# Moving the dt·x product and the release of the dt work banks between the Scalar, Vector and GpSimd engines of the MoE + Mamba kernel

A Trainium2 kernel in raw Bass, reviewed for correctness before it was run.

## The reference

~~~python
import numpy as np
import jax
import jax.numpy as jnp
def _softmax(x, axis=-1):
    return jax.nn.softmax(x, axis=axis)
def _gelu(x):
    return jax.nn.gelu(x, approximate=True)
def _silu(x):
    return jax.nn.silu(x)
def _sigmoid(x):
    return jax.nn.sigmoid(x)
def _layernorm(x, axis=-1, eps=1e-05):
    m = jnp.mean(x, axis=axis, keepdims=True)
    v = jnp.var(x, axis=axis, keepdims=True)
    return (x - m) / jnp.sqrt(v + eps)
def _scatter_add(tgt, idx, src, axis=0):
    return tgt.at[idx].add(src)
def _segment_sum(src, seg, n):
    return jax.ops.segment_sum(src, seg, n)
kernel_name = 'mk_conv_seq_d2_conv_nchw192_r2_2932e1'
def setup_inputs(seed: int=0):
    np.random.seed(seed)
    _w = jnp.asarray
    def _rec_inputs():
        import jax
        import jax.numpy as jnp
        _gk = jax.random.key(seed)
        x = -0.0002221 + 1 * jax.random.normal(jax.random.fold_in(_gk, 1), (8, 96, 64, 64), jnp.float32)
        return x
    x = _rec_inputs()
    def _L0_conv_setup():
        import jax, jax.numpy as jnp
        import numpy as np
        B, C, H, W = (8, 96, 64, 64)
        E, HID, TOP_K = (4, 192, 2)
        key = jax.random.key(seed)
        ks = jax.random.split(key, 5)
        sn = lambda k, sh, sc: jax.random.normal(k, sh, jnp.float32) * sc
        return {'x': jax.random.normal(ks[0], (B, C, H, W), jnp.float32), 'router_w': sn(ks[1], (E, C), C ** (-0.5)), 'router_b': jnp.zeros((E,), jnp.float32), 'fc1_w': sn(ks[2], (E, HID, C), C ** (-0.5)), 'fc1_b': jnp.zeros((E, HID), jnp.float32), 'fc2_w': sn(ks[3], (E, C, HID), HID ** (-0.5)), 'fc2_b': jnp.zeros((E, C), jnp.float32), 'scale': jnp.array([0.1], jnp.float32)}
    _L0_conv_all = _L0_conv_setup()
    _L0_conv_in = {k: v for k, v in _L0_conv_all.items() if k in ('router_w', 'router_b', 'fc1_w', 'fc1_b', 'fc2_w', 'fc2_b', 'scale')}
    del _L0_conv_all
    def _L1_conv_setup():
        import jax, jax.numpy as jnp
        import numpy as np
        D_MODEL = 96
        D_STATE = 16
        D_CONV = 4
        EXPAND = 2
        D_INNER = EXPAND * D_MODEL
        DT_RANK = (D_MODEL + 15) // 16
        B_SZ, H_IMG, W_IMG = (4, 32, 32)
        LN_EPS = 1e-05
        def _mamba(x, W_in, conv_w, conv_b, W_xproj, W_dt, b_dt, A_log, D, W_out):
            Bb, L, _ = x.shape
            xz = x @ W_in
            xr, z = jnp.split(xz, 2, axis=-1)
            xc = jnp.transpose(xr, (0, 2, 1))
            xc = jax.lax.conv_general_dilated(xc, conv_w[:, None, :], (1,), [(D_CONV - 1, 0)], dimension_numbers=('NCH', 'OIH', 'NCH'), feature_group_count=D_INNER)
            xr = jax.nn.silu(jnp.transpose(xc + conv_b[None, :, None], (0, 2, 1)))
            dbl = xr @ W_xproj
            dt = jax.nn.softplus(dbl[..., :DT_RANK] @ W_dt + b_dt)
            Bm = dbl[..., DT_RANK:DT_RANK + D_STATE]
            Cm = dbl[..., DT_RANK + D_STATE:]
            A = -jnp.exp(A_log)
            def step(h, inp):
                dt_t, B_t, C_t, x_t = inp
                h = jnp.exp(dt_t[:, :, None] * A) * h + (dt_t * x_t)[:, :, None] * B_t[:, None, :]
                y_t = jnp.einsum('ben,bn->be', h, C_t)
                return (h, y_t)
            h0 = jnp.zeros((Bb, D_INNER, D_STATE), x.dtype)
            xs = (dt.transpose(1, 0, 2), Bm.transpose(1, 0, 2), Cm.transpose(1, 0, 2), xr.transpose(1, 0, 2))
            _, ys = jax.lax.scan(step, h0, xs)
            y = ys.transpose(1, 0, 2) + xr * D
            y = y * jax.nn.silu(z)
            return y @ W_out
        key = jax.random.key(seed)
        ks = jax.random.split(key, 8)
        s = lambda k, shape, sc: jax.random.normal(k, shape, jnp.float32) * sc
        dt_bias = float(np.log(np.expm1(0.01)))
        return {'x': jax.random.normal(ks[0], (B_SZ, D_MODEL, H_IMG, W_IMG), jnp.float32), 'gamma': jnp.ones((D_MODEL,), jnp.float32), 'beta': jnp.zeros((D_MODEL,), jnp.float32), 'W_in': s(ks[1], (D_MODEL, 2 * D_INNER), 0.05), 'conv_w': s(ks[2], (D_INNER, D_CONV), 0.3), 'conv_b': jnp.zeros((D_INNER,), jnp.float32), 'W_xproj': s(ks[3], (D_INNER, DT_RANK + 2 * D_STATE), 0.05), 'W_dt': s(ks[4], (DT_RANK, D_INNER), 0.1), 'b_dt': jnp.full((D_INNER,), dt_bias, jnp.float32), 'A_log': jnp.log(jnp.tile(jnp.arange(1, D_STATE + 1, dtype=jnp.float32), (D_INNER, 1))), 'D': jnp.ones((D_INNER,), jnp.float32), 'W_out': s(ks[5], (D_INNER, D_MODEL), 0.05)}
    _L1_conv_all = _L1_conv_setup()
    _L1_conv_in = {k: v for k, v in _L1_conv_all.items() if k in ('gamma', 'beta', 'W_in', 'conv_w', 'conv_b', 'W_xproj', 'W_dt', 'b_dt', 'A_log', 'D', 'W_out')}
    del _L1_conv_all
    return {'x': x, 'L0_conv_router_w': _L0_conv_in['router_w'], 'L0_conv_router_b': _L0_conv_in['router_b'], 'L0_conv_fc1_w': _L0_conv_in['fc1_w'], 'L0_conv_fc1_b': _L0_conv_in['fc1_b'], 'L0_conv_fc2_w': _L0_conv_in['fc2_w'], 'L0_conv_fc2_b': _L0_conv_in['fc2_b'], 'L0_conv_scale': _L0_conv_in['scale'], 'L1_conv_gamma': _L1_conv_in['gamma'], 'L1_conv_beta': _L1_conv_in['beta'], 'L1_conv_W_in': _L1_conv_in['W_in'], 'L1_conv_conv_w': _L1_conv_in['conv_w'], 'L1_conv_conv_b': _L1_conv_in['conv_b'], 'L1_conv_W_xproj': _L1_conv_in['W_xproj'], 'L1_conv_W_dt': _L1_conv_in['W_dt'], 'L1_conv_b_dt': _L1_conv_in['b_dt'], 'L1_conv_A_log': _L1_conv_in['A_log'], 'L1_conv_D': _L1_conv_in['D'], 'L1_conv_W_out': _L1_conv_in['W_out']}
def reference(x, L0_conv_router_w, L0_conv_router_b, L0_conv_fc1_w, L0_conv_fc1_b, L0_conv_fc2_w, L0_conv_fc2_b, L0_conv_scale, L1_conv_gamma, L1_conv_beta, L1_conv_W_in, L1_conv_conv_w, L1_conv_conv_b, L1_conv_W_xproj, L1_conv_W_dt, L1_conv_b_dt, L1_conv_A_log, L1_conv_D, L1_conv_W_out):
    import jax
    import jax.numpy as jnp
    def _L0_conv_ref(x, router_w, router_b, fc1_w, fc1_b, fc2_w, fc2_b, scale):
        import jax, jax.numpy as jnp
        import numpy as np
        B, C, H, W = (8, 96, 64, 64)
        E, HID, TOP_K = (4, 192, 2)
        b, c, h, w = x.shape
        e = router_w.shape[0]
        tokens = jnp.transpose(x, (0, 2, 3, 1)).reshape(b, h * w, c)
        logits = tokens @ router_w.T + router_b
        topv, topi = jax.lax.top_k(logits, TOP_K)
        wts = jax.nn.softmax(topv, axis=-1)
        gates = jnp.sum(jax.nn.one_hot(topi, e, dtype=tokens.dtype) * wts[..., None], axis=-2)
        out = jnp.zeros_like(tokens)
        for ei in range(e):
            hid = jax.nn.gelu(tokens @ fc1_w[ei].T + fc1_b[ei], approximate=False)
            y_e = hid @ fc2_w[ei].T + fc2_b[ei]
            out = out + gates[..., ei:ei + 1] * y_e
        out = jnp.transpose(out.reshape(b, h, w, c), (0, 3, 1, 2))
        return x + scale[0] * out
    def _L1_conv_ref(x, gamma, beta, W_in, conv_w, conv_b, W_xproj, W_dt, b_dt, A_log, D, W_out):
        import jax, jax.numpy as jnp
        import numpy as np
        D_MODEL = 96
        D_STATE = 16
        D_CONV = 4
        EXPAND = 2
        D_INNER = EXPAND * D_MODEL
        DT_RANK = (D_MODEL + 15) // 16
        B_SZ, H_IMG, W_IMG = (4, 32, 32)
        LN_EPS = 1e-05
        def _mamba(x, W_in, conv_w, conv_b, W_xproj, W_dt, b_dt, A_log, D, W_out):
            Bb, L, _ = x.shape
            xz = x @ W_in
            xr, z = jnp.split(xz, 2, axis=-1)
            xc = jnp.transpose(xr, (0, 2, 1))
            xc = jax.lax.conv_general_dilated(xc, conv_w[:, None, :], (1,), [(D_CONV - 1, 0)], dimension_numbers=('NCH', 'OIH', 'NCH'), feature_group_count=D_INNER)
            xr = jax.nn.silu(jnp.transpose(xc + conv_b[None, :, None], (0, 2, 1)))
            dbl = xr @ W_xproj
            dt = jax.nn.softplus(dbl[..., :DT_RANK] @ W_dt + b_dt)
            Bm = dbl[..., DT_RANK:DT_RANK + D_STATE]
            Cm = dbl[..., DT_RANK + D_STATE:]
            A = -jnp.exp(A_log)
            def step(h, inp):
                dt_t, B_t, C_t, x_t = inp
                h = jnp.exp(dt_t[:, :, None] * A) * h + (dt_t * x_t)[:, :, None] * B_t[:, None, :]
                y_t = jnp.einsum('ben,bn->be', h, C_t)
                return (h, y_t)
            h0 = jnp.zeros((Bb, D_INNER, D_STATE), x.dtype)
            xs = (dt.transpose(1, 0, 2), Bm.transpose(1, 0, 2), Cm.transpose(1, 0, 2), xr.transpose(1, 0, 2))
            _, ys = jax.lax.scan(step, h0, xs)
            y = ys.transpose(1, 0, 2) + xr * D
            y = y * jax.nn.silu(z)
            return y @ W_out
        Bb, C, Hh, Ww = x.shape
        x_flat = x.reshape(Bb, C, Hh * Ww).transpose(0, 2, 1)
        mu = x_flat.mean(-1, keepdims=True)
        var = ((x_flat - mu) ** 2).mean(-1, keepdims=True)
        x_norm = (x_flat - mu) * jax.lax.rsqrt(var + LN_EPS) * gamma + beta
        x_in = jnp.concatenate([x_norm, x_norm[:, ::-1]], axis=0)
        out2 = _mamba(x_in, W_in, conv_w, conv_b, W_xproj, W_dt, b_dt, A_log, D, W_out)
        out_fwd, out_rev = (out2[:Bb], out2[Bb:, ::-1])
        out = (out_fwd + out_rev) * 0.5 + x_flat
        return out.transpose(0, 2, 1).reshape(Bb, C, Hh, Ww)
    def _gn(v, G=32, eps=1e-05):
        B_, C_, H_, W_ = v.shape
        g = v.reshape(B_, G, C_ // G, H_, W_)
        m = jnp.mean(g, axis=(2, 3, 4), keepdims=True)
        s = jnp.var(g, axis=(2, 3, 4), keepdims=True)
        return ((g - m) / jnp.sqrt(s + eps)).reshape(v.shape)
    def _ln_c(v, eps=1e-06):
        m = jnp.mean(v, axis=1, keepdims=True)
        s = jnp.var(v, axis=1, keepdims=True)
        return (v - m) / jnp.sqrt(s + eps)
    def _ln_t(v, eps=1e-05):
        m = jnp.mean(v, axis=-1, keepdims=True)
        s = jnp.var(v, axis=-1, keepdims=True)
        return (v - m) / jnp.sqrt(s + eps)
    def _to_tokens(v):
        B_, C_, H_, W_ = v.shape
        return v.reshape(B_, C_, H_ * W_).transpose(0, 2, 1)
    def _from_tokens(t, like):
        B_, C_, H_, W_ = like.shape
        return t.transpose(0, 2, 1).reshape(B_, C_, H_, W_)
    x = _L0_conv_ref(x, L0_conv_router_w, L0_conv_router_b, L0_conv_fc1_w, L0_conv_fc1_b, L0_conv_fc2_w, L0_conv_fc2_b, L0_conv_scale)
    x = _L1_conv_ref(x, L1_conv_gamma, L1_conv_beta, L1_conv_W_in, L1_conv_conv_w, L1_conv_conv_b, L1_conv_W_xproj, L1_conv_W_dt, L1_conv_b_dt, L1_conv_A_log, L1_conv_D, L1_conv_W_out)
    return x
_drawn_inputs = setup_inputs
def setup_inputs(seed=0):
    import zlib
    import numpy as np
    out = dict(_drawn_inputs(seed))
    spreads = {'L0_conv_router_b': (0.0, 0.8),
     'L0_conv_fc1_b': (0.0, 0.8),
     'L0_conv_fc2_b': (0.0, 0.8),
     'L1_conv_gamma': (1.0, 0.6),
     'L1_conv_beta': (0.0, 0.8),
     'L1_conv_conv_b': (0.0, 0.783),
     'L1_conv_b_dt': (-4.600165843963623, 0.6),
     'L1_conv_D': (1.0, 0.6)}
    factors = {'L1_conv_W_xproj': 8.0, 'L1_conv_W_dt': 8.0, 'L1_conv_A_log': 8.0}
    for name, (base, spread) in spreads.items():
        noise = np.random.default_rng([zlib.crc32(name.encode()), seed]).standard_normal(out[name].shape)
        drawn = base * np.exp(spread * noise) if base else spread * noise
        out[name] = jnp.asarray(drawn.astype(out[name].dtype))
    for name, factor in factors.items():
        out[name] = (out[name] * factor).astype(out[name].dtype)
    return out
~~~

## The kernel before

This version passed the check below.

Parts that the change does not touch are left out, as marked.

~~~python
import concourse.bass as bass
from concourse import mybir
from contextlib import ExitStack
import numpy as np
IMGS, C, PIX = 8, 96, 4096
E, HID = 4, 192
DI, NST, RANK, TAPS = 192, 16, 6, 4
P = 128
CH = 512
NCH = PIX // CH
NT = DI * NST // P
HT = E * HID // P
GRP = 32
DR = DI - P
BLK = IMGS * PIX // P
WIN = CH + 2 * (TAPS - 1)
PADW = PIX + 2 * (TAPS - 1)
BODIES = 2 * NCH
LN_EPS = 1e-5
BATCH = 4
NB = NT // BATCH
QUADS = NST // 4
GROUPS = DI // GRP
LOW = 2
HIGH = NB - LOW
SLOTS = 5
RING = 3
LEAD = 2
BC = 2 * NST
# ... lines 30 to 35 left out
HIGH_SLOTS = ((0, 1, 2, 0), (1, 2, 0, 1))
# ... lines 37 to 64 left out
WB = 3
D_BANKS = [("D1", 1), ("D0", 2)]
# ... lines 67 to 81 left out
PRO_PIECE = ([("GT", 2)] + [(f"H{m}", m % 3) for m in range(HT)] + [(f"G{m}", 1 - m % 2) for m in range(HT)]
             + [("Y2", 2), ("MU", 2), ("VAR", 2)])
PRO_U = [("U0", 1), ("U1", 2)]
PRO_D = list(D_BANKS)
PRO_LAST = [("GT", 2)] + [(f"H{m}", m % 3) for m in range(HT)] + [(f"G{m}", 1 + m % 2) for m in range(HT)]
PRO = [count(PRO_PIECE, i) * (NCH - 1) + count(PRO_LAST, i) + 2 * count(PRO_U, i) + count(PRO_D, i) for i in range(WB)]
def prologue_uses():
    at = [count(PRO_PIECE, i) * (NCH - 1) for i in range(WB)]
    out = []
# ... lines 91 to 106 left out
PER_IMAGE = [sum(fills(run, i) for run in kinds()) for i in range(WB)]
# ... lines 108 to 138 left out
def moe_mamba(nc, A):
    f32, bf16 = mybir.dt.float32, mybir.dt.bfloat16
    ALU, ACT, AX = mybir.AluOpType, mybir.ActivationFunctionType, mybir.AxisListType
    ctx = ExitStack()
    with ctx:
        def sb(name, shape, dt=f32):
            return ctx.enter_context(nc.sbuf_tensor(name, shape, dt))
        def sem(name):
            return ctx.enter_context(nc.semaphore(name))
        def dram(name, shape):
            return nc.dram_tensor(name, shape, f32, kind="Internal").ap()
# ... lines 150 to 188 left out
        EPS = konst[:, 0:1]
# ... lines 190 to 199 left out
        S = sb("S", [P, 3, CH])
# ... lines 201 to 205 left out
        X = sb("X", [P, SLOTS, BATCH, CH])
# ... lines 207 to 214 left out
        ps = [ctx.enter_context(nc.psum_tensor(f"ps{i}", [P, CH], f32)) for i in range(8)]
# ... lines 216 to 221 left out
        s_xl = [sem("router_x_loaded0"), sem("router_x_loaded1")]
        s_rt = sem("router_logits")
        s_rc = sem("router_copied")
        s_gm = sem("gate_math")
        s_ge = sem("gate_exp")
        s_pad = sem("padding_stored")
        s_pr = [sem(f"work_bank{i}_ready") for i in range(WB)]
        s_pf = [sem(f"work_bank{i}_free") for i in range(WB)]
        s_sp = [sem("softplus_steps_high"), sem("softplus_steps_low")]
        s_dt = [sem("dt_high_ready"), sem("dt_low_ready")]
        s_dtx = [sem("dtx_high_ready"), sem("dtx_low_ready")]
        s_slo = sem("low_stored")
        s_shi = sem("high_stored")
        s_bc = sem("bc_copied")
        s_sbc = sem("bc_stored")
        s_lo = sem("low_replicated")
        s_hi = sem("high_replicated")
        s_b = sem("b_replicated")
        s_c = sem("c_replicated")
# ... lines 241 to 278 left out
        def _(sp):
# ... lines 280 to 282 left out
            loads = [
# ... lines 284 to 286 left out
                (wx[0][:, :], A["w_x"][0:P, :]), (wx[1][:, :], A["w_x"][P:DI, :]), (wxT[:, :], A["w_xT"]),
                (wdt[:, :], A["w_dt"]), (w_d[1][DR:DR + 1, 0:DI], A["b_dt"].rearrange("c o -> o c")),
                (araw[:, :], A["a_log"]), (dvec[0][:, :], A["d"][0:P, :]), (dvec[1][:, :], A["d"][P:DI, :]),
                (wo0[:, :], A["w_out"][0:P, :]), (wo1[:, :], A["w_out_low"]),
                (red[:, :], A["c_red"]), (ident[:, :], A["c_ident"]), (mean[:, :], A["c_mean"]), (mask[:, :], A["c_mask"]),
                (X[:, 0, 0, :], A["c_perm"]),
                (hid[0:3 * E, 1, :], A["c_gate"][:, 0:CH]), (hid[0:3 * E, 2, 0:HT * P - CH], A["c_gate"][:, CH:HT * P]),
                (scl[:, :], A["scale"].partition_broadcast(P)), (rb[:, :], A["router_b"].partition_broadcast(P)),
                (hi[0:C + 1, 0, 0:2, :].rearrange("p a t -> p (a t)")[:, 0:TAPS * DI], A["conv_w"].partition_broadcast(C + 1)),
            ]
            for credit in (s_x2s, s_xns, s_out, s_slo, s_sbc, *s_ys):
                sp.sem_inc(credit, 16)
            sp.sem_inc(s_shi, 32)
            for out, src in loads:
                sp.dma_start(out, src).then_inc(s_ld, 16)
            assert len(loads) == N_LOADS
            with sp.Fori(0, IMGS) as i:
                for half in range(2):
                    wait_alone(s_rt, i * 2 + half + 1)
                    for k in range(4 * half, 4 * half + 4):
                        sp.dma_start(bR[0:C, k // 4, k % 4, :], A["x"][bass.ds(i, 1), :, k * CH:(k + 1) * CH].rearrange("o c t -> (o c) t")
                                     ).then_inc(s_xl[half], 16)
# ... lines 309 to 311 left out
            def store_x2(image, j, pc, u):
                bank, at = u.at["Y2"]
                wait_alone(s_pf[bank], at + 2)
                sp.dma_start(x2_d[bass.ds(image, 1), :, bass.ds(j * CH, CH)].rearrange("o c t -> (o c) t"), x2p[:, :]).then_inc(s_x2s, 16)
            def store_xn(image, j, pc):
                wait_alone(s_xn, pc + 2)
                sp.dma_start(xn_d[bass.ds(image, 1), 0:C, bass.ds(TAPS - 1 + j * CH, CH)].rearrange("o c t -> (o c) t"), xnp[:, :]).then_inc(s_xns, 16)
            def load_window(image, chunk, par, pieces):
                if pieces is not None:
                    wait_alone(s_xns, pieces * 16 + 16)
                sp.dma_start(win[:, par, :], xn_d[bass.ds(image, 1), :, bass.ds(chunk * CH, WIN)].rearrange("o c t -> (o c) t")).then_inc(s_win[par], 16)
            def store_low(par, u):
                bank, at = u.at["D1"]
                wait_alone(s_pf[bank], at + 2)
                sp.dma_start(lo_d[par, :, :], S[:, 2, :]).then_inc(s_slo, 16)
            def store_bc(b, par):
                wait_alone(s_bc, b + 1)
                sp.dma_start(bc_d[par, :, :], bc[DR:DR + BC, :]).then_inc(s_sbc, 16)
            def store_high(par, u):
                bank, at = u.at["D0"]
                wait_alone(s_pf[bank], at + 2)
                for k in range(2):
                    sp.dma_start(hi_d[par, P * k:P * k + P, :], S[:, k, :]).then_inc(s_shi, 16)
            def load_b(b, par):
                wait_alone(s_sbc, b * 16 + 32)
                for k in range(4):
                    rows = slice(GRP * k, GRP * k + GRP)
                    sp.dma_start(bR[rows, par, :, :].rearrange("p q t -> p (q t)"),
                                 bc_d[par, 4 * k:4 * k + 4, :].rearrange("q t -> (q t)").partition_broadcast(GRP)).then_inc(s_b, 16)
            def load_c(par):
                for k in range(4):
                    rows = slice(GRP * k, GRP * k + GRP)
                    sp.dma_start(cR[rows, par, :, :].rearrange("p q t -> p (q t)"),
                                 bc_d[par, NST + 4 * k:NST + 4 * k + 4, :].rearrange("q t -> (q t)").partition_broadcast(GRP)).then_inc(s_c, 16)
            def load_low(b, par):
                wait_alone(s_slo, b * 16 + 32)
                for k in range(4):
                    sp.dma_start(lo[GRP * k:GRP * k + GRP, :, :], lo_d[par, :, :].rearrange("(x c) t -> c x t", c=GRP)).then_inc(s_lo, 16)
            def load_high(b, par):
                wait_alone(s_shi, b * 32 + 64)
                for k in range(4):
                    sp.dma_start(hi[GRP * k:GRP * k + GRP, par, :, :], hi_d[par, :, :].rearrange("(x c) t -> c x t", c=GRP)).then_inc(s_hi, 16)
            zero = hi[0:C + 1, 1, 0, 0:TAPS - 1]
            one = hi[0:1, 1, 2:4, :].rearrange("p a t -> p (a t)")
            assert IMGS == NCH
# ... lines 357 to 360 left out
                    sp.dma_start(xn_d[bass.ds(i, 1), C:C + 1, TAPS - 1 + 1024 * k:TAPS - 1 + 1024 * (k + 1)].rearrange("o c t -> (o c) t"),
                                 one).then_inc(s_pad, 16)
            load_piece(0, 0)
            with sp.Fori(0, NCH - 1) as j:
                pad(j)
                store_x2(0, j, j, piece_uses(j))
                load_piece(0, j + 1)
                store_xn(0, j, j)
            pad(NCH - 1)
            _, _, _, rest, _ = prologue_uses()
            sp.wait_ge(s_pad, 16 * (2 + PIX // 1024) * IMGS)
            for c in range(2):
                load_window(0, c, c, NCH - 1)
            store_bc(0, 0)
            store_low(0, rest)
            store_high(0, rest)
            load_b(0, 0)
            load_low(0, 0)
            load_high(0, 0)
            load_c(0)
            def store_out(img, chunk, u):
                bank, at = u.at["OUT"]
                wait_alone(s_pf[bank], at + 2)
                sp.dma_start(A["out"][bass.ds(img, 1), :, bass.ds(chunk * CH, CH)].rearrange("o c t -> (o c) t"), xf[:, :]).then_inc(s_out, 16)
            def load_residual(img, chunk, f):
                wait_alone(s_x2s, (img + 1) * (NCH * 16) + 16)
                wait_alone(s_out, f * 16 + 16)
                sp.dma_start(xf[:, :], x2_d[bass.ds(img, 1), :, bass.ds(chunk * CH, CH)].rearrange("o c t -> (o c) t")).then_inc(s_xf, 16)
            def store_y(low, n, chunk):
                wait_alone(s_ev, n * 2 + (3 if low else 4))
                sp.dma_start(y_d[bass.ds(chunk, 1), low, :, :].rearrange("o p t -> (o p) t"), yf[:, low, :]).then_inc(s_ys[low], 16)
            def load_y(low, stored, chunk, after):
                wait_alone(s_ys[low], stored * 16 + 16)
                wait_alone(s_sum, after)
                sp.dma_start(yb[:, low, :], y_d[bass.ds(chunk, 1), low, :, :].rearrange("o p t -> (o p) t")).then_inc(s_yl[low], 16)
            def body(img, q, rev, odd, head, last, before, p0, u, even, ahead):
# ... lines 397 to 400 left out
                nrev = (rev == 1) != (last and odd == 1)
                bank, at = u.at["D1"]
                wait_alone(s_pr[bank], at + 1)
                if last and rev:
                    load_window(nimg, odd, par, (img + 1) * NCH + NCH // 2)
                elif last:
                    load_window(img, NCH - 1 - odd, par, None)
                else:
                    load_window(img, chunk_of(q, rev, odd) + (-2 if rev else 2), par, None if rev else (img + 1) * NCH - (p0 == 0))
                if fin:
                    load_residual(*finished(img, q, rev, odd))
                store_bc(n + 1, nxt)
                if fin and rev:
                    load_y(0, (img + 1) * NCH, chunk_of(q, rev, odd), n * NB + (LOW + 2))
                load_b(n + 1, nxt)
                store_low(nxt, u)
                if not odd:
                    bank, at = u.at["Y2"]
                    wait_alone(s_pr[bank], at + 1)
                    load_piece(nimg, j)
                wait_alone(s_exp, n * NT + LOW * BATCH)
                load_low(n + 1, nxt)
                if not odd:
                    store_x2(*piece_before(img, j), pc - 1, u)
                wait_alone(s_hc, n * NB + 1)
                load_c(nxt)
                store_high(nxt, u)
                if before == 0:
                    store_y(0, n - 1, NCH - 1 if rev else q * 2 + odd - 1)
                    if rev:
                        load_y(0, (img + 1) * NCH, NCH - 1, n * NB + (LOW + 2))
                load_high(n + 1, nxt)
                if fin:
                    store_out(*finished(img, q, rev, odd)[:2], u)
                if not odd:
                    store_xn(*piece_before(img, j), pc - 1)
                if not rev:
                    store_y(1, n, chunk_of(q, rev, odd))
                if nrev:
                    following = NCH - 1 if not rev else chunk_of(q, rev, odd) - 1
                    load_y(1, (img + 1) * NCH, following, n * NB + (NB + 1))
            bodies(sp, body)
            load_residual(IMGS - 1, 0, IMGS * NCH - 1)
            sp.wait_ge(s_tail, 2)
            sp.dma_start(A["out"][IMGS - 1, :, 0:CH], xf[:, :]).then_inc(s_out, 16)
            sp.wait_ge(s_out, 16 * IMGS * NCH + 16)
            sp.wait_ge(s_x2s, 16 * NCH * (IMGS + 1))
            sp.wait_ge(s_xns, 16 * NCH * (IMGS + 1))
            sp.wait_ge(s_xp, 16 * NCH * (IMGS + 1))
            for k in range(2):
                sp.wait_ge(s_ys[k], 16 * NCH * IMGS + 16)
                sp.wait_ge(s_win[k], 16 * (IMGS * BODIES // 2 + 1))
                sp.wait_ge(s_yl[k], 16 * NCH * IMGS)
# ... lines 454 to 456 left out
        def _(pe):
# ... lines 458 to 460 left out
            mm(ps[1][:, 0:DI], wxT[:, 0:P], wdt[:, :], start=True, stop=True).then_inc(s_setup_pe, 1)
            mm(ps[2][0:DR, 0:DI], wxT[:, P:DI], wdt[:, :], start=True, stop=True).then_inc(s_setup_pe, 1)
            for q in range(QUADS):
                last = mm(ps[3][:, NT * q:NT * q + NT], X[:, 0, 0, P * q:P * q + P], araw[:, :], start=True, stop=True)
# ... lines 465 to 475 left out
            def begin(u, name):
                bank, at = u.at[name]
                pe.wait_ge(s_pf[bank], at + 1)
                return p_w[bank]
            def ready(u, name, last):
# ... lines 481 to 492 left out
            def gate_rows(m, u, gt):
                if m == 0:
                    bank, at = gt.at["GT"]
                    pe.wait_ge(s_pf[bank], at + 2)
                ready(u, f"G{m}", mm(begin(u, f"G{m}")[:, :], gsel[:, m, :], gT[:, :], start=True, stop=True))
            def residual(u):
                mm(begin(u, "Y2")[0:C, :], ident[0:C, 0:C], xp[:, :], start=True, stop=False)
            def expert_out(m, u, gu):
                if gu is not None:
                    bank, at = gu.at[f"G{m}"]
                    pe.wait_ge(s_pf[bank], at + 2)
                mm(p_w[u.at["Y2"][0]][0:C, :], w2[:, m, :], hid[:, m, :], start=False, stop=False)
            def expert_bias(u):
# ... lines 506 to 523 left out
            def project_dt(par, x, u):
                for name in ("U0", "U1"):
                    bank, at = x.at[name]
                    pe.wait_ge(s_pf[bank], at + 2)
                outs = begin(u, "D1"), begin(u, "D0")
                for out, name, a, m in ((outs[0], "D1", P, DR + BC), (outs[1], "D0", 0, P)):
# ... lines 530 to 576 left out
            for m in (HT - 2, HT - 1):
                bank, at = last_piece.at[f"G{m}"]
                pe.wait_ge(s_pf[bank], at + 2)
            for par, u in ((0, first), (1, second)):
                pe.wait_ge(s_win[par], 16)
# ... lines 582 to 645 left out
        def _(act):
            A_ = nc.scalar.activation
            for credit in (*s_pf, s_bh):
                act.sem_inc(credit, 1)
            act.sem_inc(s_ev, 2)
            act.wait_ge(s_setup_pe, 3)
            A_(w_g[C:C + 1, :], ps[0][0:1, 0:DI + 2 * P], ACT.Copy).then_inc(s_setup_act, 1)
            A_(w_d[0][:, 0:DI], ps[1][:, 0:DI], ACT.Copy).then_inc(s_setup_act, 1)
            A_(w_d[1][0:DR, 0:DI], ps[2][0:DR, 0:DI], ACT.Copy).then_inc(s_setup_act, 1)
            act.wait_ge(s_gm, 1)
            A_(amat[:, :], amat[:, :], ACT.Exp).then_inc(s_setup_act, 1)
            eg = X[:, 0, 0:2, :]
            act.wait_ge(s_gm, 2)
            A_(eg, eg, ACT.Exp).then_inc(s_ge, 1)
            act.wait_ge(s_ready, 1)
            def begin(u, name):
                bank, at = u.at[name]
                act.wait_ge(s_pr[bank], at + 1)
                return p_w[bank]
            def free(u, name, ins):
                ins.then_inc(s_pf[u.at[name][0]], 1)
            def main_tables():
                nc.scalar.preload_act_table_set("natural_log_exp_and_others")
# ... lines 669 to 674 left out
            def copy_x2(u, pc):
                out = begin(u, "Y2")
                act.wait_ge(s_x2s, pc * 16 + 16)
                free(u, "Y2", A_(x2p[:, :], out[0:C, :], ACT.Copy))
            def ln_centred(u, pc):
                out = begin(u, "MU")
                act.wait_ge(s_xn, pc + 1)
                A_(sq[:, :], out[0:C, :], ACT.Square).then_inc(s_sqr, 1)
                free(u, "MU", A_(xc[:, :], out[0:C, :], ACT.Copy))
            def copy_out(u):
                free(u, "OUT", A_(xf[:, :], begin(u, "OUT")[0:C, :], ACT.Copy))
            def ln_rstd(u, pc):
                out = begin(u, "VAR")
                free(u, "VAR", A_(sq[:, :], out[0:C, :], ACT.Ln, bias=EPS[0:C, :]))
                bank, at = u.at["VAR"]
                act.wait_ge(s_pf[bank], at + 2)
                A_(sq[:, :], sq[:, :], ACT.Exp, scale=-0.5).then_inc(s_rs, 1)
            def silu_x(u, par):
                begin(u, "U1")
                for k, m in enumerate((P, DR)):
                    free(u, f"U{k}", A_(xr[k][0:m, par, :], begin(u, f"U{k}")[0:m, :], ACT.Silu, bias=cb[k][:, :]))
            def silu_z(u, zpar):
                for k, sz in ((1, sz1), (0, sz0)):
                    free(u, f"Z{k}", A_(sz[:, zpar, :], begin(u, f"Z{k}")[:, :], ACT.Silu))
            LOG = (S[:, 0, :], S[0:DR, 2, :])
            ROWS_OF = (P, DR)
            def softplus_start(k, u, b):
                act.wait_ge((s_shi, s_slo)[k], b * (32, 16)[k] + (32, 16)[k])
                A_(LOG[k], begin(u, f"D{k}")[0:ROWS_OF[k], :], ACT.Abs).then_inc(s_sp[k], 1)
                act.wait_ge(s_sp[k], b * 3 + 1)
                A_(LOG[k], LOG[k], ACT.Exp, scale=-1.0).then_inc(s_sp[k], 1)
            def softplus_log(k, b):
                act.wait_ge(s_sp[k], b * 3 + 2)
                A_(LOG[k], LOG[k], ACT.Ln, bias=1.0).then_inc(s_sp[k], 1)
            def copy_bc(u, b):
                act.wait_ge(s_sbc, b * 16 + 16)
                A_(bc[DR:DR + BC, :], p_w[u.at["D1"][0]][DR:DR + BC, :], ACT.Copy).then_inc(s_bc, 1)
            def copy_dt(k, u, b):
                act.wait_ge(s_dtx[k], b + 1)
                free(u, f"D{k}", A_(LOG[k], p_w[u.at[f"D{k}"][0]][0:ROWS_OF[k], :], ACT.Copy))
            def copy_b(n, h, par):
                if h == 0:
                    act.wait_ge(s_b, n * 64 + 64)
                act.wait_ge(s_bh, n * HIGH + (h + 1))
                A_(p_b[:, :], bR[:, par, h, :], ACT.Copy).then_inc(s_pb, 1)
            def exp_dA(n, i, par):
                if i == 0:
                    act.wait_ge(s_lo, n * 64 + 64)
                if i == LOW * BATCH:
                    act.wait_ge(s_hi, n * 64 + 64)
                act.wait_ge(s_scan, n * NT + (i - RING + 1 + 8))
                _, group = tile(i)
                dt = lo[:, group - HIGH, :] if i < LOW * BATCH else hi[:, par, group, :]
                A_(p_a[i % RING][:, :], dt, ACT.Exp, scale=amat[:, column(i):column(i) + 1]).then_inc(s_exp, 1)
            def evacuate(n, low, f):
                act.wait_ge(s_ys[low], f * 16 + 16)
                act.wait_ge(s_sum, n * NB + (NB + (LOW if low else NB)))
                A_(yf[:, low, :], p_y[:, :], ACT.Copy).then_inc(s_ev, 1)
            with act.Fori(0, NCH - 1) as j:
                u = piece_uses(j)
                copy_gates(u)
                gelu(u, range(HT))
                copy_x2(u, j)
                ln_centred(u, j)
                ln_rstd(u, j)
            last_piece, first, second, rest, _ = prologue_uses()
            copy_gates(last_piece)
            gelu(last_piece, range(HT))
            silu_x(first, 0)
            silu_x(second, 1)
            main_tables()
            for k in (1, 0):
                softplus_start(k, rest, 0)
                if k == 1:
                    copy_bc(rest, 0)
                softplus_log(k, 0)
            copy_dt(1, rest, 0)
            copy_dt(0, rest, 0)
            for i in range(LEAD):
                exp_dA(0, i, 0)
            def body(img, q, rev, odd, head, last, before, p0, u, even, ahead):
                n, pc = body_number(img, q, rev, odd), piece_number(img, q, rev)
                par, nxt = odd, 1 - odd
                nrev = (rev == 1) != (last and odd == 1)
                for i in range(NT):
                    if i + LEAD < NT:
                        exp_dA(n, i + LEAD, par)
                    else:
                        exp_dA(n + 1, i + LEAD - NT, nxt)
                    if i == 0:
                        softplus_start(1, u, n + 1)
                    if i == 1:
                        copy_bc(u, n + 1)
                        softplus_log(1, n + 1)
                    if i == 2:
                        softplus_start(0, u, n + 1)
                    if i == 3:
                        softplus_log(0, n + 1)
                    if i == 5 and before == 0:
                        evacuate(n - 1, 0, img * NCH + (NCH - 1 if rev else q * 2 + odd - 1))
                    if i == 5:
                        copy_dt(1, u, n + 1)
                        copy_b(n, 0, par)
                    if i == 6 and not odd:
                        copy_x2(u, pc - 1)
                    if i == 7:
                        copy_dt(0, u, n + 1)
                        if not odd:
                            ln_centred(u, pc - 1)
                    if i == 8:
                        if before == 1:
                            copy_out(u)
                        copy_b(n, 1, par)
                    if i == 9 and not odd:
                        copy_gates(u)
                    if i == 10 and not odd:
                        ln_rstd(u, pc - 1)
                    if i == 11:
                        gelu(u, range(3, 6) if odd else range(3))
                    if i == 12:
                        copy_b(n, 2, par)
                    if i == 13 and not rev:
                        evacuate(n, 1, img * NCH + q * 2 + odd)
                    if i == 16:
# ... lines 799 to 804 left out
            bodies(act, body)
            act.wait_ge(s_tail, 1)
            A_(xf[:, :], p_b[0:C, :], ACT.Copy).then_inc(s_tail, 1)
        @block.vector
        def _(dve):
            V = nc.vector
# ... lines 811 to 813 left out
            def link(ins):
                step[0] += 1
                ins.then_inc(s_cst, 1)
                dve.wait_ge(s_cst, step[0])
            dve.wait_ge(s_ld, 16 * N_LOADS)
            link(V.memset(konst[:, 0:1], LN_EPS))
            link(V.tensor_tensor(centre[:, :], ident[0:C, 0:C], mean[:, :], ALU.subtract))
# ... lines 821 to 835 left out
            for k in range(2):
                m = (P, DR)[k]
                link(V.tensor_scalar(diag[k][:, 0:m], ident[0:m, 0:m], dvec[k][:, :], None, ALU.mult))
                for half in range(2):
                    link(V.tensor_copy(w_d[k][0:m, DI + NST * half:DI + NST * half + NST].rearrange("p (k q) -> p k q", k=4),
                                       wx[k][:, RANK + NST * half:RANK + NST * half + NST].rearrange("p (q k) -> p k q", k=4)))
            dve.wait_ge(s_setup_pe, 4)
            spread = X[:, 1, 0, 0:QUADS * NT].rearrange("p (i c) -> p i c", c=4)
            link(V.tensor_tensor(spread, ps[3][:, 0:QUADS * NT].rearrange("p (i c) -> p i c", c=4),
                                 mask[:, :].unsqueeze(1).to_broadcast([P, NT, 4]), ALU.mult))
            V.reduce_sum(amat[:, :], spread, AX.X).then_inc(s_gm, 1)
            dve.wait_ge(s_setup_act, 4)
            link(V.tensor_scalar(amat[:, :], amat[:, :], -1.0, None, ALU.mult))
            cw = hi[0:C + 1, 0, 0:2, :].rearrange("p a t -> p (a t)")[:, 0:TAPS * DI].rearrange("p (k c) -> p k c", k=TAPS)
# ... lines 850 to 854 left out
            with dve.Fori(0, IMGS) as i:
                for half in range(2):
                    dve.wait_ge(s_rt, i * 2 + half + 3)
                    V.tensor_tensor(lg[:, bass.ds(i * 32 + 16 * half, 16), :],
                                    ps[6 + half][:, 0:16 * E].rearrange("p (b e) -> p b e", e=E),
                                    rb[:, :].unsqueeze(1).to_broadcast([P, 16, E]), ALU.add).then_inc(s_rc, 1)
            dve.wait_ge(s_rc, 2 + 2 * IMGS)
            def tmp(k, a):
                return X[:, k, a:a + 2, :].rearrange("p a t -> p (a t)").rearrange("p (b e) -> p b e", e=E)
# ... lines 864 to 878 left out
            V.tensor_tensor(eg, lg, mx.unsqueeze(2).to_broadcast([P, BLK, E]), ALU.subtract).then_inc(s_gm, 1)
            dve.wait_ge(s_ge, 1)
            link(V.tensor_tensor(gate, eg, rank, ALU.mult))
            link(V.reduce_sum(mx, gate, AX.X))
# ... lines 883 to 887 left out
            link(V.tensor_tensor(g3[:, :, 2 * E:3 * E], gate, g3[:, :, E:2 * E], ALU.subtract))
            dve.sem_inc(s_ready, 1)
            def begin(u, name):
                bank, at = u.at[name]
                dve.wait_ge(s_pr[bank], at + 1)
                return p_w[bank]
            def free(u, name, ins):
                ins.then_inc(s_pf[u.at[name][0]], 1)
            def gate_hidden(m, u):
                bank, at = u.at[f"H{m}"]
                dve.wait_ge(s_pf[bank], at + 2)
                free(u, f"G{m}", V.tensor_tensor(hid[:, m, :], begin(u, f"G{m}")[:, :], hid[:, m, :], ALU.mult))
            LOG = (S[:, 0, :], S[0:DR, 2, :])
            DTX = (S[:, 1, :], S[DR:P, 2, :])
            ROWS_OF = (P, DR)
            def make_dt(k, u, b, par):
                v = p_w[u.at[f"D{k}"][0]][0:ROWS_OF[k], :]
                dve.wait_ge(s_sp[k], b * 3 + 3)
                V.scalar_tensor_tensor(v, v, 0.0, LOG[k], op0=ALU.max, op1=ALU.add).then_inc(s_dt[k], 1)
                dve.wait_ge(s_dt[k], b + 1)
                V.tensor_tensor(DTX[k], v, xr[k][0:ROWS_OF[k], par, :], ALU.mult).then_inc(s_dtx[k], 1)
            def times_b(n, h, par):
                s = LOW + h
                if h == 0:
                    dve.wait_ge(s_hi, n * 64 + 64)
                dve.wait_ge(s_pb, n * HIGH + (h + 1))
                same, b = summed_before(par, s)
                dve.wait_ge(s_sum, n * NB + (NB * same + b + 1))
                V.tensor_tensor(X[:, slot(par, s), :, :], hi[:, par, HIGH:2 * HIGH, :],
                                p_b[:, :].unsqueeze(1).to_broadcast([P, BATCH, CH]), ALU.mult).then_inc(s_bh, 1)
            def scan(n, i, rev, par, head):
                s, j = divmod(i, BATCH)
                if j == 0:
                    if s < LOW:
                        dve.wait_ge(s_bl, n * LOW + (s + 1))
                    else:
                        dve.wait_ge(s_bh, n * HIGH + (s - LOW + 2))
                    if not head:
                        dve.wait_ge(s_carry, n * NB + (s + 2 - NB))
                dve.wait_ge(s_exp, n * NT + (i + 1))
                a, h = p_a[i % RING][:, :], X[:, slot(par, s), j, :]
                if rev:
                    a, h = a[:, ::-1], h[:, ::-1]
                V.tensor_tensor_scan(h, a, h, 0.0 if head else carry[:, i:i + 1], ALU.mult, ALU.add).then_inc(s_scan, 1)
            def gate_y(n, low, zpar):
                dve.wait_ge(s_sum, n * NB + (NB + (LOW if low else NB)))
                V.tensor_tensor(yr1[:, zpar, :] if low else yr0[:, :], p_y[:, :], (sz1 if low else sz0)[:, zpar, :], ALU.mult).then_inc(s_ev, 1)
            with dve.Fori(0, NCH - 1) as j:
                u = piece_uses(j)
                for m in range(HT):
                    gate_hidden(m, u)
            last_piece, _, _, rest, _ = prologue_uses()
            for m in range(HT):
                gate_hidden(m, last_piece)
            for k in (1, 0):
                make_dt(k, rest, 0, 0)
            def body(img, q, rev, odd, head, last, before, p0, u, even, ahead):
                fin = before == 1
                n, pc = body_number(img, q, rev, odd), piece_number(img, q, rev)
                par, nxt = odd, 1 - odd
                for i in range(NT):
                    if i == 4:
                        make_dt(1, u, n + 1, nxt)
                    if i == 6:
                        make_dt(0, u, n + 1, nxt)
                        if fin:
                            gate_y(n - 1, False, nxt)
                    if i == 13 and rev:
                        gate_y(n, True, par)
                    if i in (14, 15, 16):
                        gate_hidden((3 if odd else 0) + i - 14, u)
                    if i in (7, 11, 15, 19):
                        times_b(n, i // 4 - 1, par)
                    scan(n, i, rev, par, head)
            bodies(dve, body)
            gate_y(IMGS * BODIES - 1, False, 1)
        @block.gpsimd
        def _(pool):
            G = nc.gpsimd
            pool.sem_inc(s_hc, 1)
            pool.sem_inc(s_xn, 1)
            pool.sem_inc(s_carry, 1)
            def normalise(pc):
                pool.wait_ge(s_rs, pc + 1)
                pool.wait_ge(s_xns, pc * 16 + 16)
                G.tensor_tensor(xnp[:, :], xc[:, :], sq[:, :], ALU.mult).then_inc(s_xn, 1)
            def quads(t, par, s):
                if s < LOW:
                    return t[:, par, s::2, :].unsqueeze(2).to_broadcast([P, 2, 2, CH])
                return t[:, par, s - LOW, :].unsqueeze(1).to_broadcast([P, BATCH, CH])
            def batch(par, s):
                x = X[:, slot(par, s), :, :]
                return x.rearrange("p (b a) t -> p b a t", a=2) if s < LOW else x
            def times_b(n, s, par):
                if s == 0:
                    pool.wait_ge(s_lo, n * 64 + 64)
                    pool.wait_ge(s_b, n * 64 + 64)
                _, b = summed_before(par, s)
                pool.wait_ge(s_sum, n * NB + (b + 1))
                G.tensor_tensor(batch(par, s), lo[:, LOW:2 * LOW, :].unsqueeze(1).to_broadcast([P, 2, 2, CH]),
                                quads(bR, par, s), ALU.mult).then_inc(s_bl, 1)
            def times_c(n, s, par, rev):
                if s == 0:
                    pool.wait_ge(s_c, n * 64 + 64)
                pool.wait_ge(s_scan, n * NT + (BATCH * (s + 1) + 8))
                pool.sem_inc(s_seen, 1)
                G.tensor_copy(carry[:, BATCH * s:BATCH * s + BATCH], X[:, slot(par, s), :, 0 if rev else CH - 1]).then_inc(s_carry, 1)
                pool.wait_ge(s_carry, n * NB + (s + 2))
                G.tensor_tensor(batch(par, s), batch(par, s), quads(cR, par, s), ALU.mult).then_inc(s_hc, 1)
            with pool.Fori(0, NCH - 1) as j:
                normalise(j)
            for s in range(LOW):
                times_b(0, s, 0)
            def body(img, q, rev, odd, head, last, before, p0, u, even, ahead):
                n, pc = body_number(img, q, rev, odd), piece_number(img, q, rev)
                par, nxt = odd, 1 - odd
                times_c(n, 0, par, rev)
                times_c(n, 1, par, rev)
                times_c(n, 2, par, rev)
                times_b(n + 1, 0, nxt)
                if not odd:
                    normalise(pc - 1)
                times_c(n, 3, par, rev)
                times_b(n + 1, 1, nxt)
                times_c(n, 4, par, rev)
                times_c(n, 5, par, rev)
            bodies(pool, body)
N_LOADS = 30
def low_layout(rows, end):
    low = rows[end - DR:end]
    return np.concatenate([rows[:end - DR], low, low])
def kernel(**inputs):
    import concourse.bacc as _bacc
# ... lines 1021 to 1023 left out
    laid = {
# ... lines 1025 to 1028 left out
        "b2": np.tile(a[L0 + "fc2_b"], (3, 1)),
# ... lines 1030 to 1049 left out
    for name, v in laid.items():
        v = np.ascontiguousarray(v)
        arrays[f"in_{name}"] = v
        A[name] = nc.dram_tensor(f"in_{name}", v.shape, mybir.dt.from_np(v.dtype), kind="ExternalInput").ap()
    A["out"] = nc.dram_tensor("out", [IMGS, C, PIX], mybir.dt.float32, kind="ExternalOutput").ap()
# ... lines 1055 to 1058 left out
~~~

## The change

The step size dt no longer goes back into PSUM and out again through ScalarE. VectorE finishes the softplus straight into the SBUF staging buffer `S` and frees the work bank itself. GpSimd then forms dt·x from SBUF, putting the low half in the idle rows of `bc`, so ScalarE loses two copies per body and VectorE loses two multiplies. The stores to `lo_d` and `hi_d` now wait for GpSimd's product, and the low store becomes two DMAs.

~~~diff
--- before.py
+++ after.py
@@ -227,9 +227,8 @@
         s_pad = sem("padding_stored")
         s_pr = [sem(f"work_bank{i}_ready") for i in range(WB)]
         s_pf = [sem(f"work_bank{i}_free") for i in range(WB)]
         s_sp = [sem("softplus_steps_high"), sem("softplus_steps_low")]
-        s_dt = [sem("dt_high_ready"), sem("dt_low_ready")]
         s_dtx = [sem("dtx_high_ready"), sem("dtx_low_ready")]
         s_slo = sem("low_stored")
         s_shi = sem("high_stored")
         s_bc = sem("bc_copied")
@@ -293,11 +292,12 @@
                 (hid[0:3 * E, 1, :], A["c_gate"][:, 0:CH]), (hid[0:3 * E, 2, 0:HT * P - CH], A["c_gate"][:, CH:HT * P]),
                 (scl[:, :], A["scale"].partition_broadcast(P)), (rb[:, :], A["router_b"].partition_broadcast(P)),
                 (hi[0:C + 1, 0, 0:2, :].rearrange("p a t -> p (a t)")[:, 0:TAPS * DI], A["conv_w"].partition_broadcast(C + 1)),
             ]
-            for credit in (s_x2s, s_xns, s_out, s_slo, s_sbc, *s_ys):
+            for credit in (s_x2s, s_xns, s_out, s_sbc, *s_ys):
                 sp.sem_inc(credit, 16)
-            sp.sem_inc(s_shi, 32)
+            for credit in (s_slo, s_shi):
+                sp.sem_inc(credit, 32)
             for out, src in loads:
                 sp.dma_start(out, src).then_inc(s_ld, 16)
             assert len(loads) == N_LOADS
             with sp.Fori(0, IMGS) as i:
@@ -319,18 +319,17 @@
             def load_window(image, chunk, par, pieces):
                 if pieces is not None:
                     wait_alone(s_xns, pieces * 16 + 16)
                 sp.dma_start(win[:, par, :], xn_d[bass.ds(image, 1), :, bass.ds(chunk * CH, WIN)].rearrange("o c t -> (o c) t")).then_inc(s_win[par], 16)
-            def store_low(par, u):
-                bank, at = u.at["D1"]
-                wait_alone(s_pf[bank], at + 2)
-                sp.dma_start(lo_d[par, :, :], S[:, 2, :]).then_inc(s_slo, 16)
+            def store_low(b, par):
+                wait_alone(s_dtx[1], b + 1)
+                sp.dma_start(lo_d[par, 0:DR, :], S[0:DR, 2, :]).then_inc(s_slo, 16)
+                sp.dma_start(lo_d[par, DR:P, :], bc[0:DR, :]).then_inc(s_slo, 16)
             def store_bc(b, par):
                 wait_alone(s_bc, b + 1)
                 sp.dma_start(bc_d[par, :, :], bc[DR:DR + BC, :]).then_inc(s_sbc, 16)
-            def store_high(par, u):
-                bank, at = u.at["D0"]
-                wait_alone(s_pf[bank], at + 2)
+            def store_high(b, par):
+                wait_alone(s_dtx[0], b + 1)
                 for k in range(2):
                     sp.dma_start(hi_d[par, P * k:P * k + P, :], S[:, k, :]).then_inc(s_shi, 16)
             def load_b(b, par):
                 wait_alone(s_sbc, b * 16 + 32)
@@ -343,9 +342,9 @@
                     rows = slice(GRP * k, GRP * k + GRP)
                     sp.dma_start(cR[rows, par, :, :].rearrange("p q t -> p (q t)"),
                                  bc_d[par, NST + 4 * k:NST + 4 * k + 4, :].rearrange("q t -> (q t)").partition_broadcast(GRP)).then_inc(s_c, 16)
             def load_low(b, par):
-                wait_alone(s_slo, b * 16 + 32)
+                wait_alone(s_slo, b * 32 + 64)
                 for k in range(4):
                     sp.dma_start(lo[GRP * k:GRP * k + GRP, :, :], lo_d[par, :, :].rearrange("(x c) t -> c x t", c=GRP)).then_inc(s_lo, 16)
             def load_high(b, par):
                 wait_alone(s_shi, b * 32 + 64)
@@ -366,15 +365,14 @@
                 store_x2(0, j, j, piece_uses(j))
                 load_piece(0, j + 1)
                 store_xn(0, j, j)
             pad(NCH - 1)
-            _, _, _, rest, _ = prologue_uses()
             sp.wait_ge(s_pad, 16 * (2 + PIX // 1024) * IMGS)
             for c in range(2):
                 load_window(0, c, c, NCH - 1)
             store_bc(0, 0)
-            store_low(0, rest)
-            store_high(0, rest)
+            store_low(0, 0)
+            store_high(0, 0)
             load_b(0, 0)
             load_low(0, 0)
             load_high(0, 0)
             load_c(0)
@@ -412,9 +410,9 @@
                 store_bc(n + 1, nxt)
                 if fin and rev:
                     load_y(0, (img + 1) * NCH, chunk_of(q, rev, odd), n * NB + (LOW + 2))
                 load_b(n + 1, nxt)
-                store_low(nxt, u)
+                store_low(n + 1, nxt)
                 if not odd:
                     bank, at = u.at["Y2"]
                     wait_alone(s_pr[bank], at + 1)
                     load_piece(nimg, j)
@@ -423,9 +421,9 @@
                 if not odd:
                     store_x2(*piece_before(img, j), pc - 1, u)
                 wait_alone(s_hc, n * NB + 1)
                 load_c(nxt)
-                store_high(nxt, u)
+                store_high(n + 1, nxt)
                 if before == 0:
                     store_y(0, n - 1, NCH - 1 if rev else q * 2 + odd - 1)
                     if rev:
                         load_y(0, (img + 1) * NCH, NCH - 1, n * NB + (LOW + 2))
@@ -698,9 +696,9 @@
                     free(u, f"Z{k}", A_(sz[:, zpar, :], begin(u, f"Z{k}")[:, :], ACT.Silu))
             LOG = (S[:, 0, :], S[0:DR, 2, :])
             ROWS_OF = (P, DR)
             def softplus_start(k, u, b):
-                act.wait_ge((s_shi, s_slo)[k], b * (32, 16)[k] + (32, 16)[k])
+                act.wait_ge((s_shi, s_slo)[k], b * 32 + 32)
                 A_(LOG[k], begin(u, f"D{k}")[0:ROWS_OF[k], :], ACT.Abs).then_inc(s_sp[k], 1)
                 act.wait_ge(s_sp[k], b * 3 + 1)
                 A_(LOG[k], LOG[k], ACT.Exp, scale=-1.0).then_inc(s_sp[k], 1)
             def softplus_log(k, b):
@@ -708,11 +706,8 @@
                 A_(LOG[k], LOG[k], ACT.Ln, bias=1.0).then_inc(s_sp[k], 1)
             def copy_bc(u, b):
                 act.wait_ge(s_sbc, b * 16 + 16)
                 A_(bc[DR:DR + BC, :], p_w[u.at["D1"][0]][DR:DR + BC, :], ACT.Copy).then_inc(s_bc, 1)
-            def copy_dt(k, u, b):
-                act.wait_ge(s_dtx[k], b + 1)
-                free(u, f"D{k}", A_(LOG[k], p_w[u.at[f"D{k}"][0]][0:ROWS_OF[k], :], ACT.Copy))
             def copy_b(n, h, par):
                 if h == 0:
                     act.wait_ge(s_b, n * 64 + 64)
                 act.wait_ge(s_bh, n * HIGH + (h + 1))
@@ -747,10 +742,8 @@
                 softplus_start(k, rest, 0)
                 if k == 1:
                     copy_bc(rest, 0)
                 softplus_log(k, 0)
-            copy_dt(1, rest, 0)
-            copy_dt(0, rest, 0)
             for i in range(LEAD):
                 exp_dA(0, i, 0)
             def body(img, q, rev, odd, head, last, before, p0, u, even, ahead):
                 n, pc = body_number(img, q, rev, odd), piece_number(img, q, rev)
@@ -772,16 +765,13 @@
                         softplus_log(0, n + 1)
                     if i == 5 and before == 0:
                         evacuate(n - 1, 0, img * NCH + (NCH - 1 if rev else q * 2 + odd - 1))
                     if i == 5:
-                        copy_dt(1, u, n + 1)
                         copy_b(n, 0, par)
                     if i == 6 and not odd:
                         copy_x2(u, pc - 1)
-                    if i == 7:
-                        copy_dt(0, u, n + 1)
-                        if not odd:
-                            ln_centred(u, pc - 1)
+                    if i == 7 and not odd:
+                        ln_centred(u, pc - 1)
                     if i == 8:
                         if before == 1:
                             copy_out(u)
                         copy_b(n, 1, par)
@@ -897,16 +887,13 @@
                 bank, at = u.at[f"H{m}"]
                 dve.wait_ge(s_pf[bank], at + 2)
                 free(u, f"G{m}", V.tensor_tensor(hid[:, m, :], begin(u, f"G{m}")[:, :], hid[:, m, :], ALU.mult))
             LOG = (S[:, 0, :], S[0:DR, 2, :])
-            DTX = (S[:, 1, :], S[DR:P, 2, :])
             ROWS_OF = (P, DR)
-            def make_dt(k, u, b, par):
-                v = p_w[u.at[f"D{k}"][0]][0:ROWS_OF[k], :]
+            def make_dt(k, u, b):
                 dve.wait_ge(s_sp[k], b * 3 + 3)
-                V.scalar_tensor_tensor(v, v, 0.0, LOG[k], op0=ALU.max, op1=ALU.add).then_inc(s_dt[k], 1)
-                dve.wait_ge(s_dt[k], b + 1)
-                V.tensor_tensor(DTX[k], v, xr[k][0:ROWS_OF[k], par, :], ALU.mult).then_inc(s_dtx[k], 1)
+                free(u, f"D{k}", V.scalar_tensor_tensor(LOG[k], p_w[u.at[f"D{k}"][0]][0:ROWS_OF[k], :], 0.0, LOG[k],
+                                                        op0=ALU.max, op1=ALU.add))
             def times_b(n, h, par):
                 s = LOW + h
                 if h == 0:
                     dve.wait_ge(s_hi, n * 64 + 64)
@@ -939,18 +926,18 @@
             last_piece, _, _, rest, _ = prologue_uses()
             for m in range(HT):
                 gate_hidden(m, last_piece)
             for k in (1, 0):
-                make_dt(k, rest, 0, 0)
+                make_dt(k, rest, 0)
             def body(img, q, rev, odd, head, last, before, p0, u, even, ahead):
                 fin = before == 1
                 n, pc = body_number(img, q, rev, odd), piece_number(img, q, rev)
                 par, nxt = odd, 1 - odd
                 for i in range(NT):
                     if i == 4:
-                        make_dt(1, u, n + 1, nxt)
+                        make_dt(1, u, n + 1)
                     if i == 6:
-                        make_dt(0, u, n + 1, nxt)
+                        make_dt(0, u, n + 1)
                         if fin:
                             gate_y(n - 1, False, nxt)
                     if i == 13 and rev:
                         gate_y(n, True, par)
@@ -970,8 +957,13 @@
             def normalise(pc):
                 pool.wait_ge(s_rs, pc + 1)
                 pool.wait_ge(s_xns, pc * 16 + 16)
                 G.tensor_tensor(xnp[:, :], xc[:, :], sq[:, :], ALU.mult).then_inc(s_xn, 1)
+            DT, DTX, ROWS_OF = (S[:, 0, :], S[0:DR, 2, :]), (S[:, 1, :], bc[0:DR, :]), (P, DR)
+            def times_x(k, u, par):
+                bank, at = u.at[f"D{k}"]
+                pool.wait_ge(s_pf[bank], at + 2)
+                G.tensor_tensor(DTX[k], DT[k], xr[k][0:ROWS_OF[k], par, :], ALU.mult).then_inc(s_dtx[k], 1)
             def quads(t, par, s):
                 if s < LOW:
                     return t[:, par, s::2, :].unsqueeze(2).to_broadcast([P, 2, 2, CH])
                 return t[:, par, s - LOW, :].unsqueeze(1).to_broadcast([P, BATCH, CH])
@@ -995,14 +987,19 @@
                 pool.wait_ge(s_carry, n * NB + (s + 2))
                 G.tensor_tensor(batch(par, s), batch(par, s), quads(cR, par, s), ALU.mult).then_inc(s_hc, 1)
             with pool.Fori(0, NCH - 1) as j:
                 normalise(j)
+            _, _, _, rest, _ = prologue_uses()
+            for k in (1, 0):
+                times_x(k, rest, 0)
             for s in range(LOW):
                 times_b(0, s, 0)
             def body(img, q, rev, odd, head, last, before, p0, u, even, ahead):
                 n, pc = body_number(img, q, rev, odd), piece_number(img, q, rev)
                 par, nxt = odd, 1 - odd
+                times_x(1, u, nxt)
                 times_c(n, 0, par, rev)
+                times_x(0, u, nxt)
                 times_c(n, 1, par, rev)
                 times_c(n, 2, par, rev)
                 times_b(n + 1, 0, nxt)
                 if not odd:
~~~

## The check

The check is the build for the chip, then a run in the instruction-level simulator with its race detector on. The run must end, and the outputs must be finite and agree with the reference within bounds. The ways it can end:

A. it passes
B. a data race: two accesses to the same memory (SBUF, PSUM or DRAM) that nothing orders, a PSUM bank conflict among them
C. a semaphore race: a wait that different increments can meet, or an increment or clear that is not ordered with a wait and can change what the wait sees
D. deadlock or hang: instructions wait on each other for ever, whether the build finds the cycle, the simulator stops, or the run times out
E. NaN or inf turns up in an output or on the way
F. wrong values: finite, but they differ from the reference by more than the check allows
G. a read of memory that was never written or still holds another tile's data, or an access out of bounds
H. the build refuses the kernel: no space, an operand or instruction that the hardware rules do not allow, or a check of the builder such as low-precision accumulation
I. the chip stops the program with an error

## The review, before the run

**Release of the D banks.** This place deserves the least trust. `copy_bc` on ScalarE reads rows 64–95 of D1's bank, but VectorE now frees that bank.
- VectorE waits for `s_sp[k]` at `b * 3 + 3`, the increment of `softplus_log`.
- In the prologue and at `i == 1`, ScalarE issues `copy_bc` before `softplus_log(1, ...)`. In-order completion therefore puts the read before the free.
- The earlier version relied on the same in-order rule between `copy_bc` and `copy_dt`.
- Each use of D0 and D1 still adds exactly one to `s_pf`, so every `at` value stays right.

**New wait on GpSimd.** `pool.wait_ge(s_pf[bank], at + 2)` has one initial credit plus one free per use. PE cannot refill the bank before the previous free, so only the free of that use can bring the count to `at + 2`. SP used the same form of wait before.

**`S` and `bc`.**
- VectorE writes `LOG[k]` in place after ScalarE's third softplus step.
- GpSimd reads it after the free, then writes `S[:, 1, :]` or `bc[0:DR, :]` and increments `s_dtx[k]`.
- SP stores after `s_dtx[k] >= b + 1`, which covers VectorE's dt as well as GpSimd's product.
- The next overwrite starts with `softplus_start`, which waits for that store through `s_shi` or `s_slo`. GpSimd's own overwrite follows through ScalarE and VectorE.
- `bc[0:64]` is disjoint from `bc[64:96]`. `bc` must be fp32, since SP already stored it to an fp32 DRAM tensor without a cast.

**Counts on `s_slo`.** The credit is 32 and each body adds 2 × 16.
- `softplus_start` for b needs 32 + 32b, which means store b−1 has landed.
- `load_low` needs 32b + 64, which means store b has landed.
- SP issues store b+1 only after passing that wait, so partial increments cannot stand in. `s_shi` already works this way.

**`xr` without ScalarE's wait on `s_dtx`.** GpSimd reads `xr[k][..., nxt, :]` in body n. ScalarE should next write that half in body n+1, at i ≥ 16.
- By i = 6 of that body, `exp_dA(n+1, 8)` has waited for `s_hi`. That follows `load_high`, `store_high` and `s_dtx[0]`.
- `s_lo` covers k = 1 in the same way.
- In the prologue, body 0 waits for `s_lo` and `s_hi` at 64 before its own `silu_x`.
- Read-after-write runs from `silu_x` through U free, `project_dt`, softplus and the VectorE free to GpSimd.

**`lo_d` and `hi_d` reuse.** Store n+1 writes the half that load n−1 read. ScalarE has waited for those loads before it starts the softplus on which the store depends.

**Deadlock.** `times_x(1)` precedes `times_c(n, 0)`.
- It needs VectorE's `make_dt(1)` at i = 4, so scans 0–3 and ScalarE's step i = 1.
- Scan 3 already needed `exp_dA(n, 3)`, which ScalarE issues after the D1 softplus start. D1 therefore already had to be ready before `times_c(n, 0)`.
- The added dependencies, `copy_bc` and `softplus_log`, need only stores from body n−1.
- `times_x(0)` precedes `times_c(n, 1)`, whose scan 7 already follows `make_dt(0)` in VectorE's order.
- SP's `store_high` needs `times_c(n, 0)`, whose C rows were loaded in body n−1.
- In the prologue, GpSimd multiplies before `times_b`, and SP stores before `load_low`. No cycle appears.

**Operand rules.**
- GpSimd touches only SBUF, as the Trainium skill's PSUM page requires.
- The new VectorE instruction has one PSUM and one SBUF input, both starting at partition 0.
- GpSimd's operands all start at partition 0.

**Values and layout.**
- max(v, 0) + ln(1 + exp(−|v|)) is unchanged and stays fp32.
- `lo_d` rows 0–63 hold dt and rows 64–127 hold dt·x, as before.
- `S[DR:P, 2, :]` is no longer written, and the visible code no longer reads it.

**Remaining doubt.** The left-out lines could use `bc[0:DR]` or `s_dt`. Nothing visible suggests either.

Chances: A 87%, B 5%, C 2%, D 2%, E 0.5%, F 1%, G 1%, H 1%, I 0.5%.

Forecast: A

## The result

The version passed the check. It also gave the right result on a Trainium2 chip.

## Why

The version passed the check and gave the right result on a Trainium2 chip. No run with a part left out is shown, so the breaking slips below are "not run". Sizes: `DR` = 64, `NT` = 24, `NB` = 6, `BATCH` = 4.

**Release of D1's bank.** ScalarE reads rows 64 to 95 of the bank in `copy_bc`, while VectorE now frees it in `make_dt`. VectorE waits with `dve.wait_ge(s_sp[k], b * 3 + 3)`, and the third increment comes from `softplus_log`. ScalarE issues `copy_bc` just before `softplus_log(1, n + 1)` at `i == 1`, and in the same order in the prologue. The free therefore follows the read, as long as ScalarE works in order. Moving `copy_bc` after `softplus_log` would let VectorE free the bank with the B and C rows still unread.

**GpSimd's start.** `times_x` waits with `pool.wait_ge(s_pf[bank], at + 2)`. The bank has one initial credit and one free per use, and TensorE fills it only after `at + 1`. So only this use's free, which is the completion of the dt write into `S`, brings `at + 2`. Waiting for `at + 1` would let GpSimd read `S` before dt is there.

**Stores.** `store_low` and `store_high` changed from `s_pf` to `s_dtx`. The free no longer implies the product, so a store left on `s_pf` could have read `bc[0:DR, :]` or `S[:, 1, :]` while GpSimd was still writing it.

**Counts on `s_slo`.** The credit is now 32 and each `store_low` adds 2 × 16.
- `softplus_start` for b = 1 waits for 64, which needs both DMAs of store 0.
- `load_low` for b = 1 waits for 96, which needs both DMAs of store 1.
- SP issues store b + 1 only after `load_low` has passed the wait for store b, so at most one store pair adds to the count at a time.

The old `b * 16 + 32` in `load_low` would have let the load start before both DMAs of its store had landed; for b = 0 the credit of 32 alone meets it.

**Reuse of `S` and `bc`.** The next `softplus_start` waits for the previous stores on `s_shi` or `s_slo`. VectorE follows it through `s_sp`, and GpSimd follows VectorE through `s_pf`. GpSimd's rows 0 to 63 of `bc` do not meet ScalarE's rows 64 to 95.

**Order on GpSimd.** In the prologue, GpSimd issues `times_x` and then `times_b`. SP issues `store_low(0, 0)`, `store_high(0, 0)` and then `load_low(0, 0)`. If `times_b` came first, GpSimd would wait for `s_lo` from `load_low`. SP would stand earlier, in `store_low`, waiting for `s_dtx[1]` from a `times_x` that GpSimd had not reached.

In the body, `times_x(1, u, nxt)` precedes `times_b(n + 1, 0, nxt)`, which needs the same load. `times_x(0, u, nxt)` precedes `times_c(n, 1, par, rev)`. That one waits for eight scans of the body, and VectorE issues `make_dt(0, u, n + 1)` before the seventh.

**`xr`.** ScalarE no longer waits for `s_dtx`, but `exp_dA(n + 1, 0)` waits for `s_lo` and `exp_dA(n + 1, 8)` for `s_hi`. Both loads follow stores that follow `s_dtx`. ScalarE passes the second wait at `i == 6` of body n + 1.

**Not settled.** The `silu_x` calls inside the body, the declaration of `bc` and any other use of its low rows are among the lines left out. The pass is consistent with them being safe but does not show the ordering in code.

## On a chip

A simulator pass leaves open whether ScalarE's read in `copy_bc` really ends before the bank is freed under real timing, since no semaphore names that read to VectorE; the Trainium skill's "PSUM — Partial Sum Buffer" page says that ScalarE's queue is strict FIFO and that an increment on an engine instruction fires when it completes. The right result on the chip agrees with this, but no repeated runs are shown.

## The review in hindsight

The forecast A was right. The deciding step was the first one, which put the least trust in D1's bank: "ScalarE issues `copy_bc` before `softplus_log(1, ...)`". It asked which other engine still reads the bank once VectorE frees it, and found the order in ScalarE's own issue order.

The second deciding step was the `s_slo` account, which followed the credit, the two increments and both thresholds, and ruled out partial increments because "SP issues store b+1 only after passing that wait".

The `xr` step was as careful as the printed code allows. It said that ScalarE "should next write that half in body n+1, at i ≥ 16", which rests on left-out lines, and then gave the chain through `s_lo` and `s_hi` that would cover it. The deadlock step compared GpSimd's new waits in the body with scans already needed near that point, which is a useful test. One sentence of it says that `store_high` needs `times_c(n, 0)`: it does, through `s_dtx[0]` from `times_x(0, u, nxt)`, which GpSimd issues behind `times_c(n, 0)`. `s_hc` starts at 1 through `pool.sem_inc(s_hc, 1)` and each body adds six, so SP's wait at `n * NB + 1` needs only the products of bodies up to n − 1. That wait adds no dependency on body n, and the conclusion stands.

## What to carry to other kernels

When the release of a PSUM bank moves to another engine, list every reader of the bank, including readers of other rows, and find what puts each one before the new release. If the release no longer follows the last write of what a store reads, a store that used the release as its signal must wait on something that does. When one DMA becomes two on a semaphore, change the credit and every threshold together, since the page "DMA: Bandwidth & Descriptors" says that only the full count means the data has landed; also check that no later DMA on that semaphore can add to the count while the DMAs that the wait counts may still be in flight. When work moves to an engine with its own queue, place it before any wait on that engine that depends on its result.
